# A change to a kernel

A Trainium2 kernel in Tile. Each change is traced through the code before it is run; then its result is given, and at the end why.

## The inputs

From the reference program:

~~~python
kernel_name = 'mk_cond_seq_d4_seqx_r4_2796f5'
~~~

The reference program's inputs, by name, type and shape:

~~~text
x: float32 [4, 512, 288]
cond_1152: float32 [4, 288]
L0_cond_w_adaln: float32 [288, 1728]
L0_cond_b_adaln: float32 [1728]
L0_cond_w_qkv: float32 [288, 864]
L0_cond_b_qkv: float32 [864]
L0_cond_w_proj: float32 [288, 288]
L0_cond_b_proj: float32 [288]
L0_cond_w_gate: float32 [288, 4]
L0_cond_w1: float32 [4, 288, 1152]
L0_cond_b1: float32 [4, 1152]
L0_cond_w2: float32 [4, 1152, 288]
L0_cond_b2: float32 [4, 288]
L1_cond_W_qkv: float32 [288, 864]
L1_cond_b_qkv: float32 [864]
L1_cond_W_proj: float32 [288, 288]
L1_cond_b_proj: float32 [288]
L1_cond_W_fc1: float32 [288, 1152]
L1_cond_b_fc1: float32 [1152]
L1_cond_W_fc2: float32 [1152, 288]
L1_cond_b_fc2: float32 [288]
L1_cond_W_ada: float32 [288, 1728]
L1_cond_b_ada: float32 [1728]
L2_cond_qkv_w: float32 [288, 864]
L2_cond_qkv_b: float32 [864]
L2_cond_proj_w: float32 [288, 288]
L2_cond_proj_b: float32 [288]
L2_cond_fc1_w: float32 [288, 1152]
L2_cond_fc1_b: float32 [1152]
L2_cond_fc2_w: float32 [1152, 288]
L2_cond_fc2_b: float32 [288]
L2_cond_ada_w: float32 [288, 1728]
L2_cond_ada_b: float32 [1728]
L3_cond_qkv_w: float32 [288, 864]
L3_cond_qkv_b: float32 [864]
L3_cond_out_w: float32 [288, 288]
L3_cond_out_b: float32 [288]
L3_cond_w1: float32 [288, 1152]
L3_cond_b1: float32 [1152]
L3_cond_w2: float32 [1152, 288]
L3_cond_b2: float32 [288]
L3_cond_ada_w: float32 [288, 1728]
L3_cond_ada_b: float32 [1728]
~~~

## The kernel

This version passes the check below.

~~~python
from contextlib import ExitStack
import numpy as np
import concourse.bass as bass
import concourse.tile as tile
from concourse import mybir
from concourse._compat import with_exitstack
from concourse.masks import make_identity
F32 = mybir.dt.float32
AF = mybir.ActivationFunctionType
ALU = mybir.AluOpType
AX = mybir.AxisListType
B, S, C = 4, 512, 288
NH, HD = 16, 18
NE = 4
FF = 4 * C
P = 128
KP = 96
NK = C // KP
HP = 32
HG = P // HP
NG = NH // HG
NT = B * S // P
TB = S // P
NF = FF // P
NL = 4
EPS = 1e-6
ONE = HD
SCALE = HD**-0.5
OVER_HEADS = 2
KF = 2
RC = C - KF * P
NR = 3
CX = KF * P + NR * RC
HO = HD + 1
LEAD = 6
N_UNITS = B * NG
N_STEPS = N_UNITS * TB
ATT_GAPS = 2 * (LEAD + N_STEPS + 1)
MLP_GAPS = 2 * NF
TRIOS = [[0, 1, 2], [3, 4, 5], [6, 7, 8]]
DUOS = [[0, 1], [2, 3], [4, 5], [6, 7], [8]]
@with_exitstack
def tile_dit_blocks(ctx: ExitStack, tc: tile.TileContext, x_in, cond_t, sel_den, sel_b, w_gate, layers, out):
    nc = tc.nc
    const = ctx.enter_context(tc.tile_pool(name="const", bufs=1))
    wpool = ctx.enter_context(tc.tile_pool(name="wpool", bufs=1))
    work = ctx.enter_context(tc.tile_pool(name="work", bufs=2))
    small = ctx.enter_context(tc.tile_pool(name="small", bufs=2))
    psum = ctx.enter_context(tc.tile_pool(name="psum", bufs=1, space=bass.MemoryType.PSUM))
    dram = ctx.enter_context(tc.tile_pool(name="dram", bufs=2, space=bass.MemoryType.DRAM))
    ctx.enter_context(tc.manual_schedule())
    banks = psum.tile([P, 8, 512], F32, name="banks")
    n_layers = len(layers)
    flow = {"now": 0, "turn": 0, "others": (6, 7), "stream": None, "credit": 0.0, "rate": 0.0}
    ready = {}
    products, lanes, loads = [], [], []
    open_product, open_lane, open_load = [], [], []
    WAIT = "wait"
    def mark(key, delay=1):
        ready[key] = flow["now"] + delay
    def other():
        flow["turn"] += 1
        free = flow["others"]
        return banks[:, free[flow["turn"] % len(free)], :]
    def task(where, due, reads, gen):
        where.append((due, reads, gen))
        where.sort(key=lambda item: item[0])
    def take(where, late_only):
        for i, (due, reads, gen) in enumerate(where):
            if late_only and due > flow["now"]:
                return None
            if all(ready.get(key, 1 << 30) <= flow["now"] for key in reads):
                return where.pop(i)
        return None
    def fill(where, started, us):
        while True:
            if not started:
                item = take(where, us <= 0)
                if item is None:
                    return
                started.append(item)
            if us <= 0 and started[0][0] > flow["now"]:
                return
            try:
                took = next(started[0][2])
            except StopIteration:
                started.pop()
                continue
            if took is WAIT:
                return
            us -= took
    def gap(us):
        flow["now"] += 1
        fill(products, open_product, us)
        fill(lanes, open_lane, 0.5)
        fill(loads, open_load, 1000.0)
        if flow["stream"] is not None:
            flow["credit"] = min(flow["credit"] + flow["rate"], 2 * flow["rate"])
            while flow["credit"] > 0 and flow["stream"] is not None:
                close()
                step_stream()
    def step_stream():
        cost = next(flow["stream"], None)
        if cost is None:
            flow["stream"] = None
        else:
            flow["credit"] -= 1.0 if cost is WAIT else cost
    def rebase(start):
        for key in ready:
            ready[key] += start - flow["now"]
        flow["now"] = start
    def close():
        while open_product:
            if next(open_product[0][2], None) is None:
                open_product.pop()
    silu_c = const.tile([P, KF + 1, B], F32, name="silu_c")
    nc.sync.dma_start(silu_c[:, :KF, :], cond_t[: KF * P, :].rearrange("(k p) b -> p k b", p=P))
    nc.sync.dma_start(silu_c[:RC, KF, :], cond_t[KF * P :, :])
    selb = const.tile([P, B, P], F32, name="selb")
    x = const.tile([P, NT, C], F32, name="x")
    wg = const.tile([P, KF + 1, NE], F32, name="wg")
    ident = const.tile([P, P], F32, name="ident")
    make_identity(nc, ident)
    ones = const.tile([P, P], F32, name="ones")
    nc.gpsimd.memset(ones, 1.0)
    minus_half = const.tile([P, TB], F32, name="minus_half")
    nc.gpsimd.memset(minus_half, -0.5)
    mxs = [const.tile([P, TB, HG, HP], F32, name=f"mx{i}") for i in range(2)]
    for t in mxs:
        nc.gpsimd.memset(t, 0.0)
    nc.scalar.activation(silu_c[:, :KF], silu_c[:, :KF], AF.Silu)
    nc.scalar.activation(silu_c[:RC, KF], silu_c[:RC, KF], AF.Silu)
    w_att = {l: {} for l in range(n_layers)}
    def load_attention(l, parts=1):
        w, t = layers[l], w_att[l]
        wqk = wpool.tile([P, NK * 2 * NG * P], F32, tag="wqk", name=f"wqk{l}")
        if l == OVER_HEADS:
            t["wqkv"] = wqk[:, : NK * 3 * C].rearrange("p (k f) -> p k f", k=NK)
            nc.sync.dma_start(t["wqkv"][:KP], w["wqkv"].rearrange("(k p) f -> p k f", p=KP))
            nc.sync.dma_start(t["wqkv"][KP : KP + 1, NK - 1, :], w["bqkv"])
        else:
            wv = wpool.tile([P, NK, C], F32, tag="wv", name=f"wv{l}")
            t["wqk"] = wqk[:KP].rearrange("p (k s f) -> p k s f", k=NK, s=2)
            src = w["wqk"].rearrange("(k p) s f -> p k s f", p=KP)
            t["bqk"] = wpool.tile([P, 2, NG], F32, tag="bqk", name=f"bqk{l}")
            nc.sync.dma_start(t["bqk"], w["bqk"])
            if parts > 1:
                for s in range(2):
                    nc.sync.dma_start(t["wqk"][:, :, s, :P], src[:, :, s, :P])
            t["wv"] = wv[:KP]
            nc.sync.dma_start(t["wv"], w["wv"].rearrange("(k p) f -> p k f", p=KP))
            t["bv"] = wpool.tile([P, C], F32, tag="bv", name=f"bv{l}")
            nc.sync.dma_start(t["bv"], w["bv"].partition_broadcast(P))
            if parts > 1:
                for s in range(2):
                    nc.sync.dma_start(t["wqk"][:, :, s, P:], src[:, :, s, P:])
            else:
                nc.sync.dma_start(t["wqk"], src)
        mark(("loaded", l), 6)
        yield 0.0
    def load_projection(l):
        w, t = layers[l], w_att[l]
        wp = wpool.tile([P, NG, C], F32, tag="wp", name=f"wp{l}")
        t["wp"] = wp
        if l == OVER_HEADS:
            nc.sync.dma_start(wp[:KP, :NK, :], w["wp"].rearrange("(k p) f -> p k f", p=KP))
            nc.sync.dma_start(wp[KP : KP + 1, NK - 1, :], w["bp"])
        else:
            nc.sync.dma_start(wp, w["wp"].rearrange("(g p) f -> p g f", p=P))
        mark(("projection", l), 6)
        yield 0.0
    def scale_queries(l):
        nc.vector.tensor_scalar_mul(w_att[l]["bqk"][:, 0, :], w_att[l]["bqk"][:, 0, :], SCALE)
        mark(("weights", l))
        yield 0.2
    w_mlp = {}
    def load_mlp(l, e):
        w = layers[l]
        f = 3 * P
        t = w_mlp[l, e] = {"w1": [], "w2": []}
        for i in range(NF // 3):
            w1 = wpool.tile([P, KF * f + P], F32, tag="w1", bufs=4, name=f"w1_{l}_{e}_{i}")
            full = w1[:, : KF * f].rearrange("p (k f) -> p k f", k=KF)
            rest = w1[:, KF * f :]
            cols = slice(i * f, (i + 1) * f)
            nc.sync.dma_start(full, w["w1"][e, : KF * P, cols].rearrange("(k p) f -> p k f", p=P))
            for j in range(3):
                at = i * f + j * P
                nc.sync.dma_start(rest[j * RC : (j + 1) * RC, :], w["w1"][e, KF * P :, at : at + P])
            t["w1"].append((full, rest))
            w2 = wpool.tile([P, 3, C], F32, tag="w2", bufs=4, name=f"w2_{l}_{e}_{i}")
            nc.sync.dma_start(w2, w["w2"][e, cols, :].rearrange("(n p) c -> p n c", p=P))
            t["w2"].append(w2)
            if i == 0:
                t["b1"] = wpool.tile([P, NF], F32, tag="b1", bufs=2, name=f"b1_{l}_{e}")
                nc.sync.dma_start(t["b1"], w["b1"][e])
                t["b2"] = wpool.tile([P, C], F32, tag="b2", bufs=2, name=f"b2_{l}_{e}")
                for r in range(TB):
                    nc.sync.dma_start(t["b2"][r * HP : r * HP + 1, :], w["b2"][e : e + 1, :])
            yield 0.0
    mods, gates, rows_of, w_mod = {}, {}, {}, {}
    def load_modulation(l, half, kinds):
        w = layers[l]
        if kinds.start == 0:
            w_mod[l, half] = (
                wpool.tile([P, KF + 1, 3 * C], F32, tag="wada", name=f"wa_{l}_{half}"),
                wpool.tile([P, C], F32, tag="bada", name=f"bada_{l}_{half}"),
            )
        wa, bada = w_mod[l, half]
        at = slice(kinds.start * C, kinds.stop * C)
        src = slice((3 * half + kinds.start) * C, (3 * half + kinds.stop) * C)
        nc.sync.dma_start(wa[:, :KF, at], w["wada"][: KF * P, src].rearrange("(k p) f -> p k f", p=P))
        nc.sync.dma_start(wa[:RC, KF, at], w["wada"][KF * P :, src])
        for kind in kinds:
            src = slice((3 * half + kind) * C, (3 * half + kind + 1) * C)
            nc.sync.dma_start(bada[kind * HP : kind * HP + B, :], w["bada"][:, src].partition_broadcast(B))
        mark(("ada", l, half, kinds.stop), 6)
    def load_next_modulation(l, half):
        if half == 0:
            load_modulation(l, 1, range(3))
        elif l + 1 < n_layers:
            load_modulation(l + 1, 0, range(3))
    def mod_product(l, half, kinds):
        wa, bada = w_mod[l, half]
        if kinds.start == 0:
            rows_of[l, half] = small.tile([P, CX], F32, tag="row", name=f"row_{l}_{half}")
        row = rows_of[l, half]
        pr = other()
        for k in range(KF + 1):
            rows = slice(0, P if k < KF else RC)
            for kind in kinds:
                nc.tensor.matmul(
                    pr[kind * HP : kind * HP + B, :C], silu_c[rows, k, :],
                    wa[rows, k, kind * C : (kind + 1) * C], start=k == 0, stop=k == KF,
                )
        for kind in kinds:
            at = slice(kind * HP, kind * HP + B)
            nc.vector.tensor_tensor(row[at, :C], pr[at, :C], bada[at, :], ALU.add)
            if kind < 2 and half == 1:
                nc.gpsimd.tensor_copy(
                    row[at, C:].rearrange("p (r c) -> p r c", c=RC),
                    row[at, KF * P : C].unsqueeze(1).to_broadcast([B, NR - 1, RC]),
                )
        if kinds.stop == 3:
            mark(("gate row", l, half), 2)
            load_next_modulation(l, half)
    def modulation(l, half, kinds=range(3)):
        mod_product(l, half, kinds)
        yield 2.0
        if half == 0:
            parts = [(k * KP, KP) for k in range(NK)]
        else:
            parts = [(k * P, P) for k in range(KF)] + [(KF * P, NR * RC)]
        row = rows_of[l, half]
        mod = mods[l, half] = wpool.tile([P, 2, KF + 1, B], F32, tag=f"mod{half}", bufs=2, name=f"mod_{l}_{half}")
        if half == 0 and l == OVER_HEADS:
            nc.gpsimd.memset(mod[KP : KP + 1, 0], 0.0)
            nc.gpsimd.memset(mod[KP : KP + 1, 1], 1.0)
        yield 0.5
        for kind in range(2):
            at = slice(kind * HP, kind * HP + B)
            pt = other()
            for k, (c0, n) in enumerate(parts):
                nc.tensor.transpose(pt[:n, k * B : (k + 1) * B], row[at, c0 : c0 + n], ident[at, at])
            for k, (c0, n) in enumerate(parts):
                nc.vector.tensor_scalar_add(mod[:n, kind, k], pt[:n, k * B : (k + 1) * B], float(kind))
            yield 0.5
        mark(("mod", l, half))
    def gate_product(l, half):
        mod_product(l, half, range(2, 3))
        yield 1.5
    def gating(l, half):
        row = rows_of[l, half]
        gate = gates[l, half] = wpool.tile([P, B, C], F32, tag=f"gate{half}", name=f"gate_{l}_{half}")
        at = slice(2 * HP, 2 * HP + B)
        for b in range(B):
            pg = other()
            nc.tensor.matmul(pg[:, :C], selb[at, b, :], row[at, :C], start=True, stop=True)
            nc.scalar.copy(gate[:, b, :], pg[:, :C])
            yield 0.5
        mark(("gate", l, half))
    xh, ht = {}, {}
    held = []
    def norm(l, half, b):
        key = (l, half, b)
        n = f"{l}_{half}_{b}"
        mv = small.tile([P, TB, 2], F32, tag="mv", name=f"mv_{n}")
        for t in range(TB):
            st = small.tile([P, 6], F32, tag="st", bufs=4, name=f"st_{n}_{t}")
            nc.vector.bn_stats(st, x[:, b * TB + t, :])
            nc.vector.bn_aggr(mv[:, t, :], st)
            yield 0.6
        rstd = small.tile([P, TB], F32, tag="rstd", name=f"rstd_{n}")
        nc.vector.tensor_scalar_add(rstd, mv[:, :, 1], EPS)
        nc.gpsimd.tensor_tensor(rstd, rstd, minus_half, ALU.pow)
        while held:
            yield WAIT
        held.append(key)
        xh[key] = work.tile([P, TB, CX], F32, tag="xh", bufs=1, name=f"xh_{n}")
        yield 0.6
        for t in range(TB):
            nc.vector.tensor_scalar(
                xh[key][:, t, :C], x[:, b * TB + t, :], mv[:, t, 0:1], rstd[:, t : t + 1], ALU.subtract, ALU.mult
            )
            if t < TB - 1:
                yield 0.6
        if half == 1:
            nc.gpsimd.tensor_copy(
                xh[key][:, :, C:].rearrange("p t (r c) -> p t r c", c=RC),
                xh[key][:, :, KF * P : C].unsqueeze(2).to_broadcast([P, TB, NR - 1, RC]),
            )
        elif l == OVER_HEADS:
            nc.gpsimd.memset(xh[key][:, :, C : C + 1], 1.0)
        mark(("xh",) + key)
        yield 0.6
    def chunks(l, half, b):
        key = (l, half, b)
        mod = mods[l, half]
        if half == 0:
            ht[key] = work.tile([P, NK, S], F32, tag="ht", bufs=2, name=f"ht_{l}_{half}_{b}")
        else:
            ht[key] = work.tile([P, NK, S], F32, tag="hm", bufs=4, name=f"ht_{l}_{half}_{b}")
        for k in range(NK):
            if half == 0:
                at, n = k * KP, KP + (1 if l == OVER_HEADS and k == NK - 1 else 0)
            else:
                at, n = k * P, P if k < KF else CX - KF * P
            to = other()
            for t in range(TB):
                nc.tensor.transpose(to[:n, t * P : (t + 1) * P], xh[key][:, t, at : at + n], ident)
            nc.scalar.activation(
                ht[key][:n, k, :], to[:n, :], AF.Identity, bias=mod[:n, 0, k, b : b + 1],
                scale=mod[:n, 1, k, b : b + 1],
            )
            if k == NK - 1:
                held.remove(key)
                mark(("ht",) + key)
            yield 0.5
    def add_gated(t0, n, pp, gate, name, cw=None):
        b = t0 // TB
        upd = work.tile([P, 2, C], F32, tag="upd", bufs=2, name=f"upd_{name}")
        if cw is None:
            nc.vector.tensor_tensor(
                upd[:, :n, :], pp, gate[:, b : b + 1, :].to_broadcast([P, n, C]), ALU.mult
            )
        else:
            for j in range(n):
                nc.vector.scalar_tensor_tensor(
                    upd[:, j, :], pp[:, j, :], cw[:, t0 + j : t0 + j + 1], gate[:, b, :], ALU.mult, ALU.mult
                )
        nc.gpsimd.tensor_tensor(x[:, t0 : t0 + n, :], x[:, t0 : t0 + n, :], upd[:, :n, :], ALU.add)
    def heads(va):
        return va[:, :, : NH * HO].rearrange("p t (h d) -> p t h d", d=HO)
    def attention(l, start):
        w = w_att[l]
        PACE = (0.8, 2.0)
        qk, sums, done, ex, rec = {}, {}, {}, {}, {}
        ring = [0]
        WEIGHTS = banks[:, 3:5, :]
        SUMS = banks[:, 5, :]
        vas, counts = [], [0] * B
        def at_step(s):
            return start + 2 * (LEAD + s) + 1
        def constants():
            va = work.tile([P, TB, NH * HO + HP - HO], F32, tag="va", bufs=1, name=f"va_{l}")
            vas.append(va)
            nc.gpsimd.memset(va, 0.0)
            nc.gpsimd.memset(heads(va)[:, :, :, ONE : ONE + 1], 1.0)
            mark(("va", l))
            yield 0.5
        def count(b):
            counts[b] += 1
            if counts[b] == TB + NG:
                mark(("first products", l, b))
        def product(to, st, mv, us):
            for k in range(NK):
                nc.tensor.matmul(to, st(k), mv(k), start=k == 0, stop=k == NK - 1)
                if k < NK - 1:
                    yield us
        def values(b, t):
            pv = other()[:, :C]
            h = ht[l, 0, b]
            yield from product(pv, lambda k: h[:KP, k, t * P : (t + 1) * P], lambda k: w["wv"][:, k, :], 0.48)
            nc.vector.tensor_tensor(
                heads(vas[0])[:, t, :, :HD],
                pv.rearrange("p (h d) -> p h d", d=HD),
                w["bv"].rearrange("p (h d) -> p h d", d=HD),
                ALU.add,
            )
            count(b)
            yield 0.48
        def queries_keys(u):
            b, g = divmod(u, NG)
            h = ht[l, 0, b]
            t = work.tile([P, 2, S], F32, tag="qk", bufs=4, name=f"qk_{l}_{u}")
            for s in range(2):
                pq = other()
                yield from product(pq, lambda k: w["wqk"][:, k, s, g * P : (g + 1) * P], lambda k: h[:KP, k, :], 0.86)
                nc.scalar.activation(
                    t[:, s, :], pq, AF.Identity, bias=w["bqk"][:, s, g : g + 1], scale=1.0 if s else SCALE
                )
                if s == 0:
                    yield 0.86
            qk[u] = t
            count(b)
            yield 0.86
        def score(to, u, c, of, j):
            r = slice(j * HP, (j + 1) * HP)
            nc.tensor.matmul(to, qk[u][r, of, c * P : (c + 1) * P], qk[u][r, 1 - of, :], start=True, stop=True)
        def max_bank():
            ring[0] = (ring[0] + 1) % 3
            return banks[:, ring[0], :]
        def scores(step, half):
            maxima, weights = 0 <= step + LEAD < N_STEPS, 0 <= step < N_STEPS
            if maxima:
                mu, mc = divmod(step + LEAD, TB)
                pm = [max_bank() for _ in range(2)]
                for j in range(2):
                    score(pm[j], mu, mc, 0, 2 * half + j)
            if weights:
                wu, wc = divmod(step, TB)
                for j in range(2):
                    score(WEIGHTS[:, j, :], wu, wc, 1, 2 * (1 - half) + j)
                e = work.tile([P, 2, S], F32, tag="ex", bufs=4, name=f"ex_{l}_{step}_{half}")
                nc.scalar.activation(e, WEIGHTS, AF.Exp)
                ex[step, 1 - half] = e
                if half == 1 and wc == TB - 1:
                    mark(("qk free", l, wu), 0)
            if maxima:
                for j in range(2):
                    h = 2 * half + j
                    nc.vector.tensor_reduce(mxs[mu % 2][:, mc, h, ONE : ONE + 1], pm[j], AX.X, ALU.max)
                if half == 1 and mc == TB - 1:
                    mark(("maxima", l, mu))
        def set_maxima(u):
            pm = other()
            for c in range(TB):
                nc.tensor.transpose(
                    pm[:, c * P : (c + 1) * P], mxs[u % 2][:, c].rearrange("p j d -> p (j d)"), ident
                )
            nc.vector.tensor_tensor(qk[u][:, 0, :], pm, qk[u][:, 0, :], ALU.add)
            yield 0.5
        def sum_values(step):
            if not 0 <= step < N_STEPS:
                return
            u, c = divmod(step, TB)
            b, g = divmod(u, NG)
            for j in range(HG):
                at = (g * HG + j) * HO
                nc.tensor.matmul(
                    SUMS[j * HP : (j + 1) * HP, :], vas[0][:, c, at : at + HP], ex[step, j // 2][:, j % 2, :],
                    start=c == 0, stop=c == TB - 1,
                )
            if g == NG - 1:
                mark(("values free", l, b, c), 0)
            if c == TB - 1:
                done[u] = work.tile([P, S], F32, tag="ot", bufs=7, name=f"ot_{l}_{u}")
                nc.scalar.copy(done[u], SUMS)
                mark(("sums", l, u))
        def denominators(u):
            pd = other()
            for c in range(TB):
                nc.tensor.transpose(pd[:, c * P : (c + 1) * P], done[u][:, c * P : (c + 1) * P], ident)
            r1 = small.tile([P, TB, HG, 1], F32, tag="r1", name=f"r1_{l}_{u}")
            nc.vector.reciprocal(
                r1, pd.rearrange("p (c j d) -> p c j d", c=TB, j=HG)[:, :, :, ONE : ONE + 1]
            )
            rec[u] = work.tile([P, TB, HG, HP], F32, tag="rec", bufs=1, name=f"rec_{l}_{u}")
            nc.gpsimd.tensor_copy(rec[u], r1.to_broadcast([P, TB, HG, HP]))
            mark(("reciprocals", l, u), 2)
            yield 0.5
        def normalise(u):
            pd = other()
            for c in range(TB):
                nc.tensor.transpose(
                    pd[:, c * P : (c + 1) * P], rec[u][:, c].rearrange("p j d -> p (j d)"), ident
                )
            nc.vector.tensor_tensor(done[u], pd, done[u], ALU.mult)
            mark(("outputs", l, u))
            yield 0.5
        def project(b, t):
            pp = other()[:, :C]
            for g in range(NG):
                nc.tensor.matmul(
                    pp, done[b * NG + g][:, t * P : (t + 1) * P], w["wp"][:, g, :], start=g == 0, stop=g == NG - 1
                )
                if g < NG - 1:
                    yield 0.48
            add_gated(b * TB + t, 1, pp.unsqueeze(1), gates[l, 0], f"a_{l}_{b}_{t}")
            if t == TB - 1:
                mark(("x", l, 1, b))
            yield 0.48
        def steps():
            flow["others"] = (6, 7)
            for step in range(-LEAD, N_STEPS + 1):
                scores(step, 0)
                sum_values(step - 1)
                gap(PACE[0])
                scores(step, 1)
                gap(PACE[1])
            close()
        prev = l - 1
        idle = [] if l == 0 else [("over heads", prev)] if prev == OVER_HEADS else [("values free", prev, B - 1, TB - 1)]
        task(lanes, at_step(-LEAD) - 20, idle, constants())
        if l > 0:
            task(loads, at_step(-LEAD) - 20, [("first products", prev, B - 1)], load_attention(l))
            task(loads, at_step(-LEAD) - 20, [("x", prev, 1, B - 1)], load_projection(l))
        task(lanes, at_step(-LEAD) - 20, [("loaded", l)], scale_queries(l))
        for b in range(B):
            s0 = b * NG * TB
            last = s0 + NG * TB
            task(lanes, at_step(s0 - LEAD - 6), [("x", l, 0, b)], norm(l, 0, b))
            free = [("first products", l, b - 2)] if b >= 2 else []
            task(products, at_step(s0 - LEAD - 4), [("xh", l, 0, b), ("mod", l, 0)] + free, chunks(l, 0, b))
            for t in range(TB):
                free = ("va", l) if b == 0 else ("values free", l, b - 1, t)
                task(products, at_step(s0 + t - 1), [("ht", l, 0, b), ("weights", l), free], values(b, t))
                task(
                    products, at_step(last + 11 + t if b + 1 < B else last),
                    [("outputs", l, b * NG + g) for g in range(NG)] + [("gate", l, 0), ("projection", l)], project(b, t),
                )
            for g in range(NG):
                u, s = b * NG + g, s0 + g * TB
                free = [("qk free", l, u - 4)] if u >= 4 else idle
                task(products, at_step(s - LEAD - 1), [("ht", l, 0, b), ("weights", l)] + free, queries_keys(u))
                task(products, at_step(s + TB - LEAD + 1), [("maxima", l, u)], set_maxima(u))
                task(products, at_step(s + TB + 3), [("sums", l, u)], denominators(u))
                task(products, at_step(s + TB + 5), [("reciprocals", l, u)], normalise(u))
        return steps
    def attention_over_heads(l):
        w = w_att[l]
        GH = 4
        QUERIES = banks[:, 6, :]
        qkv, sc, pv, o, scratch, rt = {}, {}, {}, {}, {}, {}
        tiles = [(b, t) for b in range(B) for t in range(TB)]
        def kept(i, s):
            b, t = tiles[i]
            h = ht[l, 0, b]
            to = QUERIES[:, :C] if s == 0 else other()[:, :C]
            for k in range(NK):
                n = KP + (1 if k == NK - 1 else 0)
                nc.tensor.matmul(
                    to, h[:n, k, t * P : (t + 1) * P], w["wqkv"][:n, k, s * C : (s + 1) * C],
                    start=k == 0, stop=k == NK - 1,
                )
            if s == 1:
                qkv[i] = work.tile([P, 2, NH, HD], F32, tag="qk", bufs=4, name=f"kv_{l}_{i}")
            if s:
                nc.scalar.activation(
                    qkv[i][:, s - 1].rearrange("p h d -> p (h d)"), to, AF.Copy, scale=SCALE if s == 1 else 1.0
                )
        def weigh(i, g):
            hs = slice(g * GH, (g + 1) * GH)
            if g == 0:
                sc[i] = work.tile([P, NH, NH], F32, tag="hs", bufs=3, name=f"hs_{l}_{i}")
            prod = work.tile([P, GH, NH, HD], F32, tag="va", bufs=1, name=f"pq_{l}_{i}_{g}")
            nc.vector.tensor_tensor(
                prod,
                QUERIES[:, :C].rearrange("p (h d) -> p h d", d=HD)[:, hs, :].unsqueeze(2).to_broadcast([P, GH, NH, HD]),
                qkv[i][:, 0].unsqueeze(1).to_broadcast([P, GH, NH, HD]),
                ALU.mult,
            )
            nc.vector.tensor_reduce(sc[i][:, hs, :], prod, AX.X, ALU.add)
        def shift(i):
            top = small.tile([P, NH, 1], F32, tag="ht1", name=f"ht1_{l}_{i}")
            nc.vector.tensor_reduce(top, sc[i], AX.X, ALU.max)
            nc.vector.tensor_tensor(sc[i], sc[i], top.to_broadcast([P, NH, NH]), ALU.subtract)
        def weighted(i, g):
            hs = slice(g * GH, (g + 1) * GH)
            prod = work.tile([P, GH, HD, NH], F32, tag="ex", bufs=4, name=f"pv_{l}_{i}_{g}")
            nc.gpsimd.tensor_tensor(
                prod,
                sc[i][:, hs, :].unsqueeze(2).to_broadcast([P, GH, HD, NH]),
                qkv[i][:, 1].rearrange("p h d -> p d h").unsqueeze(1).to_broadcast([P, GH, HD, NH]),
                ALU.mult,
            )
            pv[i, g] = prod
        def summed(i, g):
            hs = slice(g * GH, (g + 1) * GH)
            if g == 0:
                o[i] = work.tile([P, NH, HD], F32, tag="ho", name=f"ho_{l}_{i}")
            nc.vector.tensor_reduce(o[i][:, hs, :], pv.pop((i, g)), AX.X, ALU.add)
        def finish(i):
            b, t = tiles[i]
            if t == 0:
                scratch[b] = dram.tile([NH, S, HD], F32, tag="scratch", name=f"scratch_{l}_{b}")
            den = small.tile([P, NH, 1], F32, tag="hd1", name=f"hd1_{l}_{i}")
            nc.vector.tensor_reduce(den, sc[i], AX.X, ALU.add)
            nc.vector.reciprocal(den, den)
            nc.gpsimd.tensor_tensor(o[i], o[i], den.to_broadcast([P, NH, HD]), ALU.mult)
            nc.sync.dma_start(scratch[b][:, t * P : (t + 1) * P, :].rearrange("h t d -> t h d"), o[i])
        def read(b):
            held.append(("rows", b))
            rows = work.tile([P, TB, CX], F32, tag="xh", bufs=1, name=f"rows_{l}_{b}")
            nc.sync.dma_start(
                rows[:, :, :C],
                scratch[b].rearrange("h t d -> (h t d)").rearrange("(n p c) -> p n c", p=P, c=C),
            )
            nc.gpsimd.memset(rows[:, :, C : C + 1], 1.0)
            xh["rows", b] = rows
        def turned(b, k):
            if k == 0:
                rt[b] = work.tile([P, NK, S], F32, tag="ht", bufs=2, name=f"rt_{l}_{b}")
            n = KP + (1 if k == NK - 1 else 0)
            to = other()
            for t in range(TB):
                nc.tensor.transpose(to[:n, t * P : (t + 1) * P], xh["rows", b][:, t, k * KP : k * KP + n], ident)
            nc.scalar.copy(rt[b][:n, k, :], to[:n, :])
            if k == NK - 1:
                held.remove(("rows", b))
        def project(b, t):
            pp = other()[:, :C]
            for k in range(NK):
                n = KP + (1 if k == NK - 1 else 0)
                nc.tensor.matmul(
                    pp, rt[b][:n, k, t * P : (t + 1) * P], w["wp"][:n, k, :], start=k == 0, stop=k == NK - 1
                )
            add_gated(b * TB + t, 1, pp.unsqueeze(1), gates[l, 0], f"a_{l}_{b}_{t}")
        def until(*keys):
            while any(ready.get(key, 1 << 30) > flow["now"] for key in keys):
                yield 1.0
        def normed(half, b):
            yield from until(("x", l, half, b))
            yield from norm(l, half, b)
            yield from until(("mod", l, half))
            yield from chunks(l, half, b)
        def after(b):
            while held:
                yield 0.5
            read(b)
            yield 0.1
            yield 5.0
            yield from until(("gate", l, 0), ("projection", l))
            for k in range(NK):
                turned(b, k)
                yield 1.0
            for t in range(TB):
                project(b, t)
                yield 1.2
            mark(("x", l, 1, b), 0)
            yield from normed(1, b)
        def stream():
            n = len(tiles)
            side = []
            def besides(k=1):
                for _ in range(k):
                    while side:
                        c = next(side[0], None)
                        if c is None:
                            side.pop(0)
                        else:
                            yield c
                            break
            yield from until(("loaded", l))
            yield from normed(0, 0)
            for s in (1, 2, 0):
                kept(0, s)
                yield 0.3
            for i in range(n + 2):
                b, t = divmod(i, TB)
                if i < n and t == 1 and b + 1 < B:
                    side.append(normed(0, b + 1))
                if t == 2 and b and i < n:
                    side.append(after(b - 1))
                if i < n and t == 3:
                    while ("ht", l, 0, b + 1) not in ready and side:
                        yield from besides()
                for g in range(4):
                    if i < n:
                        weigh(i, g)
                        if g in (1, 2) and i + 1 < n:
                            kept(i + 1, g)
                        yield 2.8
                    yield from besides()
                if i < n:
                    shift(i)
                    if i + 1 < n:
                        kept(i + 1, 0)
                    else:
                        mark(("first products", l, B - 1), 2)
                    if i % 2:
                        for j in (i - 1, i):
                            nc.scalar.activation(sc[j], sc[j], AF.Exp)
                    yield 0.9
                if i % 2 and i < n:
                    for g in range(4):
                        if i >= 2:
                            summed(i - 2, g)
                        weighted(i - 1, g)
                        yield 1.4
                    if i >= 2:
                        finish(i - 2)
                elif i >= 2:
                    for g in range(4):
                        summed(i - 2, g)
                        if i - 1 < n:
                            weighted(i - 1, g)
                        yield 1.4
                    finish(i - 2)
                yield 0.7
                yield from besides(2)
            while side:
                yield from besides()
            mark(("over heads", l))
            yield from after(B - 1)
        return stream()
    lg = const.tile([P, NT, NE], F32, name="lg")
    cw = const.tile([P, NE, NT], F32, name="cw")
    def logits(l, b):
        pl = other()
        h = ht[l, 1, b]
        for t in range(TB):
            for k in range(KF + 1):
                rows = slice(0, P if k < KF else RC)
                nc.tensor.matmul(
                    pl[:, t * NE : (t + 1) * NE], h[rows, k, t * P : (t + 1) * P], wg[rows, k, :],
                    start=k == 0, stop=k == KF,
                )
        nc.vector.tensor_copy(lg[:, b * TB : (b + 1) * TB].rearrange("p t e -> p (t e)"), pl[:, : TB * NE])
        mark(("logits", l, b))
        yield 4.5
    def routing(l):
        rank = const.tile([P, NT, NE], F32, name="rank")
        for e in range(NE):
            nc.gpsimd.memset(rank[:, :, e : e + 1], float(e))
        for i in range(NE):
            for j in range(i + 1, NE):
                gt = small.tile([P, NT, 1], F32, tag="gt", name=f"gt_{l}_{i}_{j}")
                nc.vector.tensor_tensor(gt, lg[:, :, j : j + 1], lg[:, :, i : i + 1], ALU.is_gt)
                nc.vector.tensor_tensor(rank[:, :, i : i + 1], rank[:, :, i : i + 1], gt, ALU.add)
                nc.vector.tensor_tensor(rank[:, :, j : j + 1], rank[:, :, j : j + 1], gt, ALU.subtract)
        top = const.tile([P, NT, 1], F32, name="top")
        nc.vector.tensor_reduce(top, lg, AX.X, ALU.max)
        nc.vector.tensor_tensor(lg, lg, top.to_broadcast([P, NT, NE]), ALU.subtract)
        nc.scalar.activation(lg, lg, AF.Exp)
        nc.vector.tensor_single_scalar(rank, rank, 1.5, ALU.is_lt)
        nc.vector.tensor_tensor(lg, lg, rank, ALU.mult)
        nc.vector.tensor_reduce(top, lg, AX.X, ALU.add)
        nc.vector.reciprocal(top, top)
        nc.vector.tensor_tensor(
            cw.rearrange("p e t -> p t e"), lg, top.to_broadcast([P, NT, NE]), ALU.mult
        )
        mark(("routing", l))
        yield 0.6
    pending_down = []
    def mlp(l, e, b, groups, experts=False, last=True, hook=None):
        h, w, gate = ht[l, 1, b], w_mlp[l, e], gates[l, 1]
        func = AF.Gelu if l == 2 else AF.Gelu_apprx_tanh
        US = 0.5
        def up(fs):
            for j, f in enumerate(fs):
                full = w["w1"][f // 3][0]
                for k in range(KF):
                    nc.tensor.matmul(
                        banks[:, 4 + j, :], full[:, k, (f % 3) * P : (f % 3 + 1) * P], h[:, k, :],
                        start=k == 0, stop=False,
                    )
                gap(US)
            hid = []
            for j, f in enumerate(fs):
                r = slice((f % 3) * RC, (f % 3 + 1) * RC)
                nc.tensor.matmul(banks[:, 4 + j, :], w["w1"][f // 3][1][r, :], h[r, KF, :], start=False, stop=True)
            for j, f in enumerate(fs):
                t = work.tile([P, S], F32, tag="ot", bufs=7, name=f"hid_{l}_{e}_{b}_{f}")
                nc.scalar.activation(t, banks[:, 4 + j, :], func, bias=w["b1"][:, f : f + 1])
                hid.append(t)
            return hid
        def down(fs, hid):
            if fs[0] == 0:
                for t in range(TB):
                    r = slice(t * HP, t * HP + 1)
                    nc.tensor.matmul(banks[:, t, :C], ones[r, :], w["b2"][r, :], start=True, stop=False)
            for f, hf in zip(fs, hid):
                for t in range(TB):
                    nc.tensor.matmul(
                        banks[:, t, :C], hf[:, t * P : (t + 1) * P], w["w2"][f // 3][:, f % 3, :],
                        start=False, stop=f == NF - 1,
                    )
                if f < NF - 1:
                    gap(US)
            if hook is not None and fs[-1] % 3 == 2:
                hook(fs[-1] // 3)
            if fs[-1] == NF - 1:
                for i in range(TB // 2):
                    t0 = b * TB + 2 * i
                    add_gated(
                        t0, 2, banks[:, 2 * i : 2 * i + 2, :C], gate, f"m_{l}_{e}_{b}_{i}",
                        cw[:, e, :] if experts else None,
                    )
                    if l == n_layers - 1:
                        nc.sync.dma_start(
                            out[t0 * P : (t0 + 2) * P, :].rearrange("(t p) c -> p t c", p=P), x[:, t0 : t0 + 2, :]
                        )
                if last:
                    mark(("x", l + 1, 0, b))
                gap(US)
        for fs in groups:
            hid = up(fs)
            if pending_down:
                pending_down.pop()()
            pending_down.append(lambda fs=fs, hid=hid: down(fs, hid))
    starts, pos = {}, 200
    for l in range(n_layers):
        if l != OVER_HEADS:
            starts["attention", l] = pos
            pos += ATT_GAPS
        starts["mlp", l] = pos
        pos += MLP_GAPS * B * (NE if l == 0 else 1)
    load_modulation(0, 0, range(2))
    for b in range(B):
        nc.sync.dma_start(
            x[:, b * TB : (b + 1) * TB, :], x_in[b * S : (b + 1) * S, :].rearrange("(t p) c -> p t c", p=P)
        )
        mark(("x", 0, 0, b), 0)
        if b == 0:
            list(load_attention(0, parts=2))
            nc.sync.dma_start(selb[2 * HP : 2 * HP + B], sel_b)
            load_modulation(0, 0, range(2, 3))
    list(load_projection(0))
    nc.sync.dma_start(wg[:, :KF, :], w_gate[: KF * P, :].rearrange("(k p) e -> p k e", p=P))
    nc.sync.dma_start(wg[:RC, KF, :], w_gate[KF * P :, :])
    list(load_mlp(0, 0))
    steps = {}
    for l in range(n_layers):
        if l == OVER_HEADS:
            base = starts["mlp", l - 1]
            first = base + 4
        else:
            base = starts["attention", l]
            first = base - 60 if l else -100
            steps[l] = attention(l, base)
        if l == 0:
            task(products, -100, [], modulation(l, 0, range(2)))
            task(products, base, [("mod", l, 0)], gate_product(l, 0))
        else:
            task(products, first, [("ada", l, 0, 3), ("gate", l - 1, 0)], modulation(l, 0))
        before = [("x", l - 1, 1, B - 1)] if l else []
        task(products, base + 20, [("gate row", l, 0)] + before, gating(l, 0))
        before = [("gate", l - 1, 1)] if l else []
        task(products, base + 40, [("ada", l, 1, 3)] + before, modulation(l, 1))
        before = [("mlp", l - 1)] if l else []
        task(products, base + 60, [("gate row", l, 1)] + before, gating(l, 1))
        if l == OVER_HEADS:
            task(loads, base, [("first products", l - 1, B - 1)], load_attention(l))
            task(loads, base, [("x", l - 1, 1, B - 1)], load_projection(l))
            continue
        for b in range(B):
            due = base + 2 * (LEAD + (b + 1) * NG * TB + 24)
            task(lanes, due, [("x", l, 1, b)], norm(l, 1, b))
            task(products, due + 4, [("xh", l, 1, b), ("mod", l, 1)], chunks(l, 1, b))
            if l == 0:
                task(products, due + 8, [("ht", l, 1, b)], logits(l, b))
        if l == 0:
            task(lanes, starts["mlp", 0] + 12, [("logits", 0, b) for b in range(B)], routing(0))
        else:
            task(loads, base, [("mlp", l - 1)], load_mlp(l, 0))
    flow["now"] = -1
    while ready.get(("ht", 0, 0, 0), 1 << 30) > flow["now"]:
        gap(0.5)
    rebase(starts["attention", 0] - 12)
    for _ in range(12):
        gap(1.0)
    def lead_attention(l):
        rebase(starts["attention", l])
        steps[l]()
        assert flow["now"] == starts["mlp", l]
        flow["others"] = (7,)
    def flush(l):
        while pending_down:
            pending_down.pop()()
        close()
        mark(("mlp", l), 0)
    def loader(l, e):
        tiles = load_mlp(l, e)
        next(tiles)
        return lambda i: next(tiles, None)
    lead_attention(0)
    for e in range(NE):
        for b in range(B):
            hook = loader(0, e + 1) if e + 1 < NE and b == B - 1 else None
            mlp(0, e, b, TRIOS, True, e == NE - 1, hook)
    flush(0)
    lead_attention(1)
    flow["stream"], flow["rate"] = attention_over_heads(OVER_HEADS), 3.1
    for b in range(B):
        mlp(1, 0, b, DUOS, hook=loader(2, 0) if b == B - 1 else None)
    flush(1)
    for b in range(B):
        while ready.get(("ht", 2, 1, b), 1 << 30) > flow["now"]:
            gap(0.5)
        mlp(2, 0, b, DUOS)
    flush(2)
    lead_attention(3)
    for b in range(B):
        mlp(3, 0, b, TRIOS)
    flush(3)
    assert not products and not lanes and not loads, (products, lanes, loads)
_NAMES = [
    dict(qkv="L0_cond_{}_qkv", proj="L0_cond_{}_proj", ada="L0_cond_{}_adaln", fc1="L0_cond_{}1", fc2="L0_cond_{}2"),
    dict(qkv="L1_cond_{W}_qkv", proj="L1_cond_{W}_proj", ada="L1_cond_{W}_ada", fc1="L1_cond_{W}_fc1", fc2="L1_cond_{W}_fc2"),
    dict(qkv="L2_cond_qkv_{}", proj="L2_cond_proj_{}", ada="L2_cond_ada_{}", fc1="L2_cond_fc1_{}", fc2="L2_cond_fc2_{}"),
    dict(qkv="L3_cond_qkv_{}", proj="L3_cond_out_{}", ada="L3_cond_ada_{}", fc1="L3_cond_{}1", fc2="L3_cond_{}2"),
]
def _lay_out(inputs):
    def get(l, part, which):
        pattern = _NAMES[l][part]
        if "{W}" in pattern:
            return np.asarray(inputs[pattern.replace("{W}", "W" if which == "w" else "b")])
        return np.asarray(inputs[pattern.format(which)])
    arrays = {
        "x": np.asarray(inputs["x"]).reshape(B * S, C),
        "cond_t": np.asarray(inputs["cond_1152"]).T,
        "w_gate": np.asarray(inputs["L0_cond_w_gate"]),
    }
    sel_den = np.zeros((HG, HP, HG, HP), np.float32)
    sel_b = np.zeros((B, B, P), np.float32)
    for j in range(HG):
        sel_den[j, ONE, j, :] = 1.0
    for b in range(B):
        sel_b[b, b, :] = 1.0
    arrays["sel_den"] = sel_den.reshape(P, P)
    arrays["sel_b"] = sel_b
    for l in range(NL):
        w, bias = get(l, "qkv", "w"), get(l, "qkv", "b")
        e = NE if l == 0 else 1
        arrays.update({
            f"{l}_wada": get(l, "ada", "w"),
            f"{l}_bada": get(l, "ada", "b").reshape(1, 6 * C),
            f"{l}_w1": get(l, "fc1", "w").reshape(e, C, FF),
            f"{l}_b1": get(l, "fc1", "b").reshape(e, NF, P).transpose(0, 2, 1),
            f"{l}_w2": get(l, "fc2", "w").reshape(e, FF, C),
            f"{l}_b2": get(l, "fc2", "b").reshape(e, C),
        })
        if l == OVER_HEADS:
            arrays.update({
                f"{l}_wqkv": w,
                f"{l}_bqkv": bias.reshape(1, 3 * C),
                f"{l}_wp": get(l, "proj", "w"),
                f"{l}_bp": get(l, "proj", "b").reshape(1, C),
            })
            continue
        wqk = np.zeros((C, 2, NH, HP), np.float32)
        wqk[..., :HD] = w[:, : 2 * C].reshape(C, 2, NH, HD)
        bqk = np.zeros((2, NH, HP), np.float32)
        bqk[..., :HD] = bias[: 2 * C].reshape(2, NH, HD)
        bqk[1, :, ONE] = -1.0
        wp = np.zeros((NH, HP, C), np.float32)
        wp[:, :HD, :] = get(l, "proj", "w").reshape(NH, HD, C)
        wp[0, ONE, :] = get(l, "proj", "b")
        arrays.update({
            f"{l}_wqk": wqk.reshape(C, 2, NH * HP),
            f"{l}_bqk": bqk.reshape(2, NG, P).transpose(2, 0, 1),
            f"{l}_wv": w[:, 2 * C :],
            f"{l}_bv": bias[2 * C :].reshape(1, C),
            f"{l}_wp": wp.reshape(NH * HP, C),
        })
    return {k: np.ascontiguousarray(v) for k, v in arrays.items()}
def _build(tc, nc, ins, out, n_layers=NL):
    layers = [
        {k.removeprefix(f"{l}_"): ap for k, ap in ins.items() if k.startswith(f"{l}_")} for l in range(n_layers)
    ]
    tile_dit_blocks(
        tc, ins["x"], ins["cond_t"], ins["sel_den"], ins["sel_b"], ins["w_gate"], layers, out
    )
def kernel(**inputs):
    import concourse.bacc as bacc
    from concourse.bass_utils import run_bass_kernel_spmd
    nc = bacc.Bacc("TRN2", target_bir_lowering=False, num_devices=1)
    laid = _lay_out(inputs)
    ins = {
        k: nc.dram_tensor(f"in_{k}", v.shape, mybir.dt.from_np(v.dtype), kind="ExternalInput").ap()
        for k, v in laid.items()
    }
    out = nc.dram_tensor("out_x", (B * S, C), F32, kind="ExternalOutput").ap()
    with tile.TileContext(nc) as tc:
        _build(tc, nc, ins, out)
    r = run_bass_kernel_spmd(nc, [{f"in_{k}": v for k, v in laid.items()}], core_ids=[0])
    return r.results[0]["out_x"].reshape(B, S, C)
~~~

## The check

Each version is built for the chip and then run in the instruction-level simulator with its race detector on. The run must end, and the outputs must be finite and agree with the reference within bounds. A version can fail by a data race, a semaphore race, a deadlock, NaN or inf, wrong values, a read of memory that it has not written, or a refusal by the build. The simulator fills memory that was never written with NaN and refuses most reads of bytes that still belong to an earlier tile. Tile gives a tile its slot at its first write; tiles of one tag take their slots in the order in which the code first writes them, while other ready work may be reordered; a deadlock over slots is found when the kernel is built.

## Change 1, to the kernel above

~~~diff
--- before.py
+++ after.py
@@ -671,7 +671,7 @@
                         if g in (1, 2) and i + 1 < n:
                             kept(i + 1, g)
                         yield 2.8
-                    yield from besides()
+                    yield from besides(3)
                 if i < n:
                     shift(i)
                     if i + 1 < n:
@@ -682,23 +682,15 @@
                         for j in (i - 1, i):
                             nc.scalar.activation(sc[j], sc[j], AF.Exp)
                     yield 0.9
-                if i % 2 and i < n:
-                    for g in range(4):
-                        if i >= 2:
-                            summed(i - 2, g)
+                for g in range(4):
+                    if i >= 2:
+                        summed(i - 2, g)
+                    if 1 <= i <= n:
                         weighted(i - 1, g)
-                        yield 1.4
-                    if i >= 2:
-                        finish(i - 2)
-                elif i >= 2:
-                    for g in range(4):
-                        summed(i - 2, g)
-                        if i - 1 < n:
-                            weighted(i - 1, g)
-                        yield 1.4
+                    yield 1.4
+                if i >= 2:
                     finish(i - 2)
                 yield 0.7
-                yield from besides(2)
             while side:
                 yield from besides()
             mark(("over heads", l))
@@ -881,10 +873,11 @@
             mlp(0, e, b, TRIOS, True, e == NE - 1, hook)
     flush(0)
     lead_attention(1)
-    flow["stream"], flow["rate"] = attention_over_heads(OVER_HEADS), 3.1
+    flow["stream"], flow["rate"] = attention_over_heads(OVER_HEADS), 4.0
     for b in range(B):
         mlp(1, 0, b, DUOS, hook=loader(2, 0) if b == B - 1 else None)
     flush(1)
+    flow["rate"] = 5.0
     for b in range(B):
         while ready.get(("ht", 2, 1, b), 1 << 30) > flow["now"]:
             gap(0.5)
~~~

### Trace

1. The hunks, in order.
 - Hunk 1: `besides()` becomes `besides(3)` after each of four `weigh` calls. It touches the side generators, hence tags "xh", "ht", "hm" and bank 7 through `other()`.
 - Hunk 2: the two branches around `summed`/`weighted` merge into one loop, and `besides(2)` at the end of a trip goes. It touches tags "ex", "ho" and "hs".
 - Hunk 3: the stream rate goes from 3.1 to 4.0.
 - Hunk 3 also: the rate becomes 5.0 after `flush(1)`.

2. Merged loop, n = 16.
 - i=0: nothing is emitted, four extra yields.
 - i=1: `weighted(0,g)` only, as before.
 - i=2 and a middle trip i=7: `summed(i-2,g)` then `weighted(i-1,g)`, then `finish(i-2)`.
 - i=16: `summed(14)`, `weighted(15)`; the old test 15<16 agrees with 1<=16<=16.
 - i=17: `summed(15)` only.

 The Exp of tile i-1 is emitted at trip i-1 or at trip i, before `weighted(i-1)`. "ex" has 4 slots, and `summed(i-2,g)` precedes the write that reuses its slot. "hs" with 3 slots: sc[i] replaces sc[i-3], finished at trip i-1. "qk" with 4: qkv[i+1] replaces qkv[i-3], last read at trip i-2. This hunk changes no value.

3. Side steps per trip. The old code gave 4 before `kept(i + 1, 0)` and 2 at the end. The new code gives 12, all of them before `shift(i)` and `kept(i + 1, 0)`. What does a side generator emit that must come after `kept(i + 1, 0)`? The tag "ht" has `bufs=2` and holds both `ht[2,0,b]` and `rt[b]`. Written order in the stream: ht0, ht1, ht2, rt0, ht3, rt1, rt2, rt3. The last reader of ht(b) is `kept(4b+3, 0)`, emitted at trip 4b+2 after `shift`. `after(b-1)` is appended at `t == 2 and b`, the start of trip 4b+2. So rt0 needs ht1's slot (last read at trip 6) and rt1 needs ht2's slot (last read at trip 10).

4. Lengths. `norm` yields 9 times (4, 1, 3, 1) and `chunks` 3 times, so `normed` takes 12 side steps plus waits. `after` yields 0.1, then 5.0, and on its third step calls `turned(b, 0)`, whose `nc.scalar.copy(rt[b]...)` is the first write of rt[b]. With no waits, `turned` is side step 15 after `normed(0,b+1)` is appended at trip 4b+1. In the old code only 6+4 = 10 steps come before `kept(4b+3, 0)`, so `turned` could never overtake. In the new code 12+12 = 24 steps do. Overtaking needs at most 9 waiting steps.

5. Clock. Count gaps from the start of layer 1's MLP. With DUOS each b takes 18 gaps, and its last `down` comes after the next b's first `up`. The marks ("x",2,0,b) become ready at 20, 38, 56 and 72. The stream waits on `until` with whole units until gap 20, so cost c falls in gap floor(c/4)+20. Could `held` from norm(1,1,3) delay it? Its projections are overdue by gap 3 and run at once; norm and chunks proceed one step a gap and end near 19. Any further delay would lower the number of waits below.

6. First trips. `normed(0,0)` and three `kept` cost 7.8; i=0 costs 18.4, c=26.2. At i=1 `normed(0,1)` burns 12 waits, c=56.6. At i=2 x is ready at c>=72, five steps run, c=85.0. At i=3 the `while` loop finishes ht1; c=107.3. i=4 ends at 125.7.

7. i=5: x(2,0,2) needs c>=144. Nine waits burn up to c=143.1, then three steps of `normed(0,2)`. i=6: nine more steps end it after g=2; at g=3 `after(0)` takes its three steps. So `turned(0, 0)` is emitted just before `kept(7, 0)`. Does this alone hang? The ACT copy waits for ht1's release, which needs `kept(7,0)` on PE, next in line there and writing bank 6, not bank 7. On a per-engine order this one could drain, as both fall at c=176.3 and 177.3, gap 64, with no MLP work between. It is marginal and not relied on.

8. Trips 7 to 10. `after(0)` has 21 steps in all: 3 at i=6, 12 at i=7, 6 at i=8. The end of i=8 is past gap 72, so x(2,0,3) is already ready when `normed(0,3)` is appended at i=9. It needs no waits and its 12 steps fill trip 9 exactly. ht3 takes the slot rt0 left, since `project(0,t)` is long emitted. At i=10 `after(1)` is at the head, `held` is empty, and gate and projection are marked. Its three steps fit in the `besides(3)` after g=0, so `turned(1, 0)` is emitted there.

9. State at that point. The two "ht" slots hold ht2, still to be read by `kept(11,1)`, `kept(11,2)` and `kept(11,0)`, and ht3, to be read from trip 11 on. The copy into rt1 must wait for ht2's release. The transposes of `turned(1,0)` filled `other()`, and `flow["others"] = (7,)` makes that bank 7 always. At g=1 `kept(11, 1)` writes `other()[:, :C]`, bank 7 again, so it must wait for the blocked copy to read bank 7. Under `tc.manual_schedule()` PE issues its instructions in the order written, so nothing later on PE, `kept(11,2)` and `kept(11,0)` included, can pass.

10. Can reordering save it? The kernel is under `tc.manual_schedule()`, and the bank 7 dependency is a true write-after-read: kept(11,1) after the copy, the copy after ht2's release, the release after kept(11,1). The cycle is copy → release → matmul → copy. Could the higher rates or a late start avoid it? A later start only brings x ready at smaller c, which means fewer waits and an earlier `turned`.

11. Remaining places. "hm" has 4 slots: ht(2,1,0) follows MLP b=2 of layer 1, so ht(1,1,0) is no longer read. `scratch` is read after the fourth `finish` of its b, emitted at trip 4b+5, before `after(b)` is appended at 4b+6. rt2 can take rt1's slot. The rates change only emission times. No new operand or shape appears.

12. Weighing. Values and other tags hold. The fault is `besides(3)`: rt1 asks for a slot of "ht" before the last reads of ht2 are emitted, and those reads stand behind the blocked bank 7. It may already bite with rt0 at trip 6, and it follows from the counts at trip 10. The forecast is a deadlock over slots, found when the kernel is built.

Verdict before the run: it deadlocks (chance of passing: 5 in 100).

### Result

The version deadlocked.

~~~text
DeadlockException: Deadlock detected!
Tile rt_2_1_7754 (needed by I-7759, InstTensorCopy from kernel.py::608) is waiting for a slot of tag 'ht' of pool 'work' (bufs=2); all of that tag's slots are held by ht_2_0_2_7298, ht_2_0_3_7697.
If the tiles on a line above must be live at the same time, raise bufs= for their tag or give some of them another tag.
  line 968, in kernel: with tile.TileContext(nc) as tc:
~~~

## Trying a fix

Steps 8 to 10 found this fault: `rt_2_1_7754` is rt1, I-7759 most likely its first copy in `turned(1, 0)`, and the holders `ht_2_0_2_7298` and `ht_2_0_3_7697` are ht2 and ht3. A repair must append `after(b - 1)` only once `kept(4b+3, 0)` is emitted.

~~~diff
--- before.py
+++ after.py
@@ -661,6 +661,4 @@
                 if i < n and t == 1 and b + 1 < B:
                     side.append(normed(0, b + 1))
-                if t == 2 and b and i < n:
-                    side.append(after(b - 1))
                 if i < n and t == 3:
                     while ("ht", l, 0, b + 1) not in ready and side:
@@ -677,4 +675,6 @@
                     if i + 1 < n:
                         kept(i + 1, 0)
+                        if t == 2 and b:
+                            side.append(after(b - 1))
                     else:
                         mark(("first products", l, B - 1), 2)
~~~

Every read of ht(b) now precedes rt(b-1), whatever the rate, so the slot is released without anything behind bank 7. Scratch is complete earlier still, and trips 7 and 8 offer 24 steps for the 21 of `after(0)`. The remaining risk is layer 3: ht(3,0,0) and ht(3,0,1) could both precede rt3. By count, rt3 comes within about five gaps of ht(2,1,2), and ht(3,0,1) roughly ten gaps later, so a pass is likely. Chance of passing: 84 in 100.

The patched version passed the check.

The pass confirms that this build no longer deadlocks; the patched version was not run on a chip, and no run tested the merged loop or either rate alone. The patch cures the fault. It gives up starting `after(b - 1)` before `kept(4b+3, 0)`. "must append" is false: it suffices that `turned(b - 1, 0)` comes later, so `after` could instead wait on a mark set behind that `kept`. The forecast's gap counts for layer 3 stay estimates.

## Why change 1 failed

A tile takes its slot at its first write, by the check's text, so with two slots that write must not stand ahead of the reads that release the one it needs where those reads in turn wait for the blocked instruction. Here `kept(11, 1)` waits for the copy into rt1 to read bank 7, and the copy waits for the slot that `kept(11, 1)` and the reads after it release. The order of those reads and of the write comes from the code. Before the change, 6 + 4 = 10 side steps came before `kept(4b+3, 0)`, while `turned` is step 15 after `normed(0, b+1)` is appended, even with no waits.

On a chip. The build stops while the instructions are being ordered, so no program exists and nothing reaches a chip.

The trace in hindsight. The forecast of a deadlock was right. Steps 8 and 9 decided it, and both hold. Step 7's open doubt is settled: the build named rt_2_1, so the wait of rt_2_0 was not what stopped it. Step 5's end of layer 1's norm and chunks "near 19" was estimated, not traced; the result does not depend on it, since fewer waits only bring `turned` earlier. The patched version keeps `besides(3)`, which shows that three side steps a call cause no deadlock in this build once `after(b - 1)` joins `side` behind the last read.

To carry over. When more steps of a side generator are run per trip, count whether it can first-write a tile of a shared tag before the main stream has emitted the last reads of the tile whose slot it needs. If it can, check whether those reads wait for the blocked instruction, through a PSUM bank that they share with it or through the order of an engine's queue. Where they do not, as step 7 argues for rt0, the order of emission alone need not deadlock.
